# A change to a kernel

A Trainium2 kernel in Tile. Each change is traced through the code before it is run; then its result is given, and at the end why.

## The inputs

From the reference program:

~~~python
kernel_name = 'mk_recurrent_d1_jaxref_r4_5720d6'
~~~

The reference program's inputs, by name, type and shape:

~~~text
L0_attn_x: float32 [2, 2048, 256]
L0_attn_Ws: float32 [16, 256]
L0_attn_bs: float32 [16]
L0_attn_Wi: float32 [16, 256]
L0_attn_bi: float32 [16]
L0_attn_Wo: float32 [256, 16]
L0_attn_bo: float32 [256]
L0_attn_Wg: float32 [256, 256]
L0_attn_bg: float32 [256]
L0_attn_ln_w: float32 [256]
L0_attn_ln_b: float32 [256]
L0_attn_A: float32 [16, 16]
L0_ffn_input_ids: int32 [2, 128]
L0_ffn_gate_w: float32 [16, 256]
L0_ffn_gate_b: float32 [16]
L0_ffn_w13: float32 [16, 256, 256]
L0_ffn_w2: float32 [16, 256, 128]
L0_ffn_w13_s: float32 [256, 256]
L0_ffn_w2_s: float32 [256, 128]
~~~

## The kernel

This version passes the check below.

~~~python
from contextlib import ExitStack
import concourse.bass as bass
import concourse.tile as tile
from concourse import mybir
from concourse.masks import make_identity, make_upper_triangular
from concourse._compat import with_exitstack
F32 = mybir.dt.float32
F16 = mybir.dt.float16
I32 = mybir.dt.int32
U32 = mybir.dt.uint32
AF = mybir.ActivationFunctionType
ALU = mybir.AluOpType
AX = mybir.AxisListType
LN_EPS = 1e-5
TOPK = 4
ROUTE_SCALE = 2.5
WARM = (8, 1)
OTHERS = (1, 1)
RANKING = (0, 3)
PACES = (0.8, 0.6, 0.6)
NPACE = (0.5, 0.9)
FPACE = (0.9, 0.8)
RPACE = (0.8, 0.4)
BY_DVE = (0, 1, 1, 0)
SPACE = 0.5
RSQRT_GUESS = 1597463007.0
@with_exitstack
def kernel_body(
    ctx: ExitStack,
    tc: tile.TileContext,
    x: bass.AP,
    WsT: bass.AP,
    bs: bass.AP,
    WiT: bass.AP,
    bi: bass.AP,
    WoT: bass.AP,
    bo: bass.AP,
    WgT: bass.AP,
    bg: bass.AP,
    ln_w: bass.AP,
    ln_b: bass.AP,
    AT: bass.AP,
    gwT: bass.AP,
    gb: bass.AP,
    w13T: bass.AP,
    w2T: bass.AP,
    w13sT: bass.AP,
    w2sT: bass.AP,
    out: bass.AP,
):
    nc = tc.nc
    B, S, D = x.shape
    N = AT.shape[0]
    E = gwT.shape[1]
    I = w2T.shape[1]
    P = 128
    NC = D // P
    NG = 4
    J = B * S // (NG * P)
    L = 32
    LATE = 12
    CH = P * J // L
    T = 2 * P
    STARTS = (0, J, 20, 28)
    JT = [b - a for a, b in zip(STARTS, STARTS[1:] + (NG * J,))]
    RP = [jt * P for jt in JT]
    OPEN = (True, True, False, False)
    NT = [jt * TOPK for jt in JT]
    MT = [24, 36, 20, 8]
    PARTS = range(len(JT))
    TAKES = [h > 0 and OPEN[h - 1] for h in PARTS]
    LEAST = [max(0, NT[h] - (E - 1) - (E if TAKES[h] else 0)) for h in PARTS]
    WHOLE = [sum(NT[:h]) + E * h for h in PARTS]
    LASTS = [WHOLE[h] + NT[h] for h in PARTS]
    JM, NM = max(JT), max(NT)
    FETCH = ((9, 7, 0, 1), (9, 0, 1, 2, 3, 7))
    ONE = N
    assert B == 2 and NC == 2 and I == P and J == 8 and N == 16 and max(RP) <= 4096
    const = ctx.enter_context(tc.tile_pool(name="const", bufs=1))
    keep = ctx.enter_context(tc.tile_pool(name="keep", bufs=4))
    work = ctx.enter_context(tc.tile_pool(name="work", bufs=2))
    small = ctx.enter_context(tc.tile_pool(name="small", bufs=1))
    ps_gu = ctx.enter_context(tc.tile_pool(name="ps_gu", bufs=2, space=bass.MemoryType.PSUM))
    ps_y = ctx.enter_context(tc.tile_pool(name="ps_y", bufs=2, space=bass.MemoryType.PSUM))
    ps_t = ctx.enter_context(tc.tile_pool(name="ps_t", bufs=2, space=bass.MemoryType.PSUM))
    ps_r = ctx.enter_context(tc.tile_pool(name="ps_r", bufs=1, space=bass.MemoryType.PSUM))
    ps_b = ctx.enter_context(tc.tile_pool(name="ps_b", bufs=1, space=bass.MemoryType.PSUM))
    dram = ctx.enter_context(tc.tile_pool(name="dram", bufs=1, space=bass.MemoryType.DRAM))
    ctx.enter_context(tc.manual_schedule())
    def quarter(t, g):
        half = S // 2
        return t[g // 2, (g % 2) * half : (g % 2 + 1) * half, :].rearrange("(p j) d -> p j d", j=J)
    def place(g, j):
        i = g * J + j
        h = max(h for h in PARTS if STARTS[h] <= i)
        return h, i - STARTS[h]
    def within(g, j0, j1):
        while j0 < j1:
            h, at = place(g, j0)
            j2 = min(j1, j0 + JT[h] - at)
            yield h, at, j0, j2
            j0 = j2
    xs = dram.tile([(LASTS[-1] + E) * P, D], F32, tag="xs", name="xs")
    ys = dram.tile([(LASTS[-1] + E) * P, D], F32, tag="ys", name="ys")
    scattered = {h: [] for h in PARTS}
    def rows_to(t, h):
        return t[0 : (LASTS[h] + E) * P, :]
    def pair_of(rows, t):
        return rows.rearrange("(t p) d -> p t d", p=P)[:, t : t + 2, :]
    def one_of(rows, t):
        return rows[t * P : (t + 1) * P, :]
    xn = {}
    def home(shape, name, *keys):
        at = PLACES[keys]
        return keep.tile(shape, F32, tag=f"big{at}", name=name, bufs=1)
    PLACES = {("xn", g): g for g in range(NG)}
    PLACES.update({("xnT", g): NG + g for g in range(NG)})
    PLACES.update({("gate", 0): 2 * NG, ("gate", 1): NG, ("gate", 2): NG + 1, ("gate", 3): NG + 2})
    PLACES.update({("oh", h): 2 * NG + 1 for h in PARTS})
    def load_x(g):
        xn[g] = home([P, J, D], f"xn_{g}", "xn", g)
        for j in range(0, J, 2):
            nc.sync.dma_start(out=xn[g][:, j : j + 2, :], in_=quarter(x, g)[:, j : j + 2, :])
    warm = const.tile([P, 1], F32, name="warm")
    nc.vector.memset(warm, 0.0)
    nc.scalar.activation(warm, warm, AF.Silu)
    load_x(0)
    gw = const.tile([P, NC, E], F32, name="gw")
    nc.scalar.dma_start(out=gw, in_=gwT.rearrange("(c p) e -> p c e", p=P))
    gbb = const.tile([P, E], F32, name="gbb")
    nc.scalar.dma_start(out=gbb, in_=gb.broadcast_to([P, E]))
    lnw = const.tile([P, NC, 1], F32, name="lnw")
    nc.scalar.dma_start(out=lnw, in_=ln_w.rearrange("(c p) o -> p c o", p=P))
    wsw = const.tile([P, NC, N], F32, name="wsw")
    nc.scalar.dma_start(out=wsw, in_=WsT.rearrange("(c p) n -> p c n", p=P))
    wiw = const.tile([P, NC, N], F32, name="wiw")
    nc.scalar.dma_start(out=wiw, in_=WiT.rearrange("(c p) n -> p c n", p=P))
    lnb = const.tile([P, NC, 1], F32, name="lnb")
    nc.scalar.dma_start(out=lnb, in_=ln_b.rearrange("(c p) o -> p c o", p=P))
    wg = const.tile([P, NC, D], F32, name="wg")
    nc.scalar.dma_start(out=wg, in_=WgT.rearrange("(c p) e -> p c e", p=P))
    brow = work.tile([1, D + 2 * N], F32, tag="yt", name="brow")
    nc.scalar.dma_start(out=brow[:, 0:D], in_=bg)
    nc.scalar.dma_start(out=brow[:, D : D + N], in_=bs)
    nc.scalar.dma_start(out=brow[:, D + N : D + 2 * N], in_=bi)
    gin = const.tile([P, NC, E + N], F32, name="gin")
    ident = const.tile([P, P], F32, name="ident")
    make_identity(nc, ident)
    ones = const.tile([P, P], F32, name="ones")
    nc.gpsimd.memset(ones, 1.0)
    iota_e = const.tile([P, E, JM], F16, name="iota_e")
    nc.gpsimd.iota(iota_e, pattern=[[1, E], [0, JM]], base=0, channel_multiplier=0,
                   allow_small_or_imprecise_dtypes=True)
    iota_p = const.tile([P, 1], F32, name="iota_p")
    nc.gpsimd.iota(iota_p, pattern=[[1, 1]], base=0, channel_multiplier=1,
                   allow_small_or_imprecise_dtypes=True)
    before = const.tile([P, P], F32, name="before")
    make_upper_triangular(nc, before, diag=False)
    going = {}
    for n in sorted(set(JT)):
        going[n] = const.tile([P, E, n], F16, name=f"going_{n}")
        nc.gpsimd.memset(going[n], 1.0)
        nc.gpsimd.memset(going[n][:, :, 0:1], 0.0)
    u_tok = const.tile([P, J, NG, 32], F32, name="u_tok")
    nc.gpsimd.memset(u_tok, 0.0)
    nc.gpsimd.memset(u_tok[:, :, :, ONE : ONE + 1], 40.0)
    a_bd = const.tile([P, P], F32, name="a_bd")
    nc.gpsimd.memset(a_bd, 0.0)
    h_in = const.tile([P, CH], F32, name="h_in")
    nc.gpsimd.memset(h_in, 0.0)
    tick = const.tile([1, 1], F32, name="tick")
    bcat = const.tile([P, D + N], F32, name="bcat")
    w13s = const.tile([P, NC, 2 * I], F32, name="w13s")
    w2s = const.tile([P, D], F32, name="w2s")
    w13 = const.tile([P, E, NC, 2 * I], F32, name="w13")
    w2 = const.tile([P, E, D], F32, name="w2")
    wob = const.tile([P, D], F32, name="wob")
    def load_shared():
        nc.sync.dma_start(out=w13s, in_=w13sT.rearrange("(c p) f -> p c f", p=P))
        nc.sync.dma_start(out=w2s, in_=w2sT)
    def load_experts():
        for e in range(0, E, 4):
            for c in range(NC):
                nc.sync.dma_start(
                    out=w13[:, e : e + 4, c, :],
                    in_=w13T[e : e + 4, c * P : (c + 1) * P, :].rearrange("e p f -> p e f"),
                )
            nc.sync.dma_start(
                out=w2[:, e : e + 4, :], in_=w2T[e : e + 4].rearrange("e p f -> p e f")
            )
    def load_others():
        for g in range(NG):
            nc.sync.dma_start(out=a_bd[32 * g : 32 * g + N, 32 * g : 32 * g + N], in_=AT)
            nc.sync.dma_start(out=wob[32 * g : 32 * g + N, :], in_=WoT)
            nc.sync.dma_start(out=wob[32 * g + ONE : 32 * g + ONE + 1, :], in_=bo)
    def input_weights():
        nc.vector.tensor_copy(gin[:, :, 0:E], gw)
        nc.vector.tensor_add(wsw, wsw, wiw)
        for c in range(NC):
            nc.vector.tensor_scalar_mul(gin[:, c, E : E + N], wsw[:, c, :], lnw[:, c, :])
    def weights():
        nc.vector.tensor_add(brow[:, D : D + N], brow[:, D : D + N], brow[:, D + N : D + 2 * N])
        lnb_r = work.tile([P, NC, P], F32, tag="yt", name="lnb_r")
        for c in range(NC):
            nc.scalar.activation(lnb_r[:, c, :], ones, AF.Copy, scale=lnb[:, c, :])
        yield 0.6
        pb = ps_t.tile([P, 512], F32, tag="xt", name="pb")
        for rhs, w, at in ((wg, D, 0), (wsw, N, D)):
            for c in range(NC):
                nc.tensor.matmul(
                    pb[:, at : at + w], lhsT=lnb_r[:, c, :], rhs=rhs[:, c, :],
                    start=(c == 0), stop=False,
                )
            nc.tensor.matmul(
                pb[:, at : at + w], lhsT=ones[0:1, :], rhs=brow[:, at : at + w],
                start=False, stop=True,
            )
        nc.scalar.copy(bcat, pb[:, 0 : D + N])
        for c in range(NC):
            nc.scalar.activation(wg[:, c, :], wg[:, c, :], AF.Copy, scale=lnw[:, c, :])
        yield 1.0
    gate, hhs, sc, rs2, xnT = {}, {}, {}, {}, {}
    def rsqrt(rs, v, h):
        bits = small.tile(list(v.shape), I32, tag="bits", name="bits")
        t = small.tile(list(v.shape), F32, tag="t", name="t")
        nc.vector.tensor_single_scalar(bits, v.bitcast(I32), 1, op=ALU.logical_shift_right)
        nc.vector.tensor_scalar_mul(h, v, -0.5)
        nc.vector.tensor_scalar(rs.bitcast(I32), bits, -1.0, RSQRT_GUESS, ALU.mult, ALU.add)
        for _ in range(3):
            yield 0.5
            nc.vector.tensor_mul(t, rs, rs)
            nc.vector.tensor_mul(t, t, h)
            nc.vector.scalar_tensor_tensor(rs, t, 1.5, rs, ALU.add, ALU.mult)
        yield 0.2
    def norms(segs, hurry=False):
        tiles = [(g, j) for g, j0, j1 in segs for j in range(j0, j1)]
        n, name = len(tiles), "_".join(f"{g}{j0}" for g, j0, _ in segs)
        st = small.tile([P, n, 6], F32, tag="st", name=f"st_{name}")
        mv = small.tile([P, n, 2], F32, tag="mv", name=f"mv_{name}")
        for i, (g, j) in enumerate(tiles):
            nc.vector.bn_stats(st[:, i, :], xn[g][:, j, :])
            nc.vector.bn_aggr(mv[:, i, :], st[:, i, :])
            if i % 2:
                yield 1.1
        v = small.tile([P, 2, n], F32, tag="v", name=f"v_{name}")
        h = small.tile([P, 2, n], F32, tag="h", name=f"h_{name}")
        rs = small.tile([P, 2, n], F32, tag="rs", name=f"rs_{name}", bufs=4)
        i = 0
        for g, j0, j1 in segs:
            rs2[g, j0, j1] = rs[:, 1, i : i + j1 - j0]
            for j in range(j0, j1):
                rs2[g, j] = rs[:, 1, i : i + 1]
                i += 1
        def second():
            nc.vector.reciprocal(v[:, 1, :], v[:, 0, :])
            nc.vector.tensor_mul(v[:, 1, :], v[:, 1, :], mv[:, :, 1])
            nc.vector.tensor_scalar_add(v[:, 1, :], v[:, 1, :], LN_EPS)
        nc.vector.tensor_scalar_add(v[:, 0, :], mv[:, :, 1], LN_EPS)
        if hurry:
            yield from rsqrt(rs[:, 0, :], v[:, 0, :], h[:, 0, :])
        else:
            second()
            yield from rsqrt(rs, v, h)
            shift = small.tile([P, n], F32, tag="shift", name=f"shift_{name}")
            nc.vector.scalar_tensor_tensor(
                shift, mv[:, :, 0], -1.0, rs[:, 0, :], ALU.mult, ALU.mult
            )
        for i, (g, j) in enumerate(tiles):
            if hurry or i % 2:
                nc.vector.tensor_scalar(
                    xn[g][:, j, :], xn[g][:, j, :], mv[:, i, 0:1], rs[:, 0, i : i + 1],
                    ALU.subtract, ALU.mult,
                )
            else:
                nc.scalar.activation(
                    xn[g][:, j, :], xn[g][:, j, :], AF.Identity,
                    bias=shift[:, i : i + 1], scale=rs[:, 0, i : i + 1],
                )
            if i % 2:
                yield 0.7
        if hurry:
            input_weights()
            second()
            yield from rsqrt(rs[:, 1, :], v[:, 1, :], h[:, 1, :])
    def turn_x(g, jj):
        pt = ps_t.tile([P, NC, T], F32, tag="xt", name=f"pt_{g}_{jj}")
        for c in range(NC):
            for b in range(2):
                nc.tensor.transpose(
                    pt[:, c, b * P : (b + 1) * P], xn[g][:, jj + b, c * P : (c + 1) * P], ident
                )
        nc.scalar.copy(xnT[g][:, jj // 2], pt)
    def scores_of(h, at, n):
        if h not in sc:
            sc[h] = small.tile([P, JT[h], E], F32, tag=f"sc{h}", name=f"sc_{h}")
        return sc[h][:, at : at + n, :]
    inputs_of, fronted = {}, set()
    def front(g, j0=0, j1=J):
        pg = ps_b.tile([P, J, E + N], F32, tag="tab", name=f"pg_{g}_{j0}")
        if g not in xnT:
            xnT[g] = home([P, J // 2, NC, T], f"xnT_{g}", "xnT", g)
        turn_x(g, j0)
        yield 0.5
        if g == 0:
            for jj in range(j0, j1, 2):
                if jj + 2 < j1:
                    turn_x(g, jj + 2)
                    yield 0.5
                for b in range(2):
                    for c in range(NC):
                        nc.tensor.matmul(
                            pg[:, jj + b, :], lhsT=xnT[g][:, jj // 2, c, b * P : (b + 1) * P],
                            rhs=gin[:, c, :], start=(c == 0), stop=(c == NC - 1),
                        )
                yield 0.4
            got = pg.rearrange("p (q b) n -> p q b n", b=2)
        else:
            for jj in range(j0 + 2, j1, 2):
                turn_x(g, jj)
                yield 0.5
            W = E + N
            up = pg.rearrange("p j n -> p (j n)")
            for c in range(NC):
                for q in range(J // 2):
                    nc.tensor.matmul(
                        up[q * W : (q + 1) * W, :], lhsT=gin[:, c, :], rhs=xnT[g][:, q, c, :],
                        start=(c == 0), stop=(c == NC - 1),
                    )
            sT = work.tile([P, 2, P], F32, tag="hh", name=f"sT_{g}")
            nc.scalar.copy(sT, up.rearrange("p (b t) -> p b t", b=2))
            yield 1.0
            ps = ps_t.tile([P, 2, J // 2, W], F32, tag="xt", name=f"ps_{g}")
            for b in range(2):
                nc.tensor.transpose(ps[:, b].rearrange("p q n -> p (q n)"), sT[:, b, :], ident)
            got = ps.rearrange("p b q n -> p q b n")
        for h, at, a, b in within(g, j0, j1):
            nc.scalar.activation(
                scores_of(h, at, b - a).rearrange("p (q b) n -> p q b n", b=2),
                got[:, a // 2 : b // 2, :, 0:E], AF.Tanh, scale=0.5,
            )
        if g == 0:
            us = small.tile([P, J, N], F32, tag="us", name="us")
            nc.scalar.copy(us.rearrange("p (q b) n -> p q b n", b=2), got[:, :, :, E : E + N])
            inputs_of[0] = us.rearrange("p (q b) n -> p q b n", b=2)
        else:
            inputs_of[g] = got[:, :, :, E : E + N]
            inputs(g)
        fronted.add(g)
        yield 0.6
    def inputs(g):
        u = u_tok[:, :, g, 0:N]
        nc.vector.tensor_mul(
            u.rearrange("p (q b) n -> p q b n", b=2), inputs_of[g],
            rs2[g, 0, J].rearrange("p (q b) -> p q b", b=2).unsqueeze(3).broadcast_to([P, J // 2, 2, N]),
        )
        nc.vector.tensor_add(
            u, u, bcat[:, D : D + N].unsqueeze(1).broadcast_to([P, J, N])
        )
    def project(g, early=False, j0=0, j1=J):
        if g not in gate:
            gate[g] = home([P, J, D], f"gate_{g}", "gate", g)
            hhs[g] = keep.tile([P, J * P], F32, tag="hhs", name=f"hhs_{g}")
        xT = {j: xnT[g][:, j // 2] for j in range(j0, j1, 2)}
        for j in range(j0, j1, 2):
            for b in range(2):
                pc = ps_y.tile([P, 512], F32, tag="y", name=f"pc_{g}_{j}_{b}")
                for c in range(NC):
                    nc.tensor.matmul(
                        pc[:, 0:D], lhsT=xT[j][:, c, b * P : (b + 1) * P], rhs=wg[:, c, :],
                        start=(c == 0), stop=(c == NC - 1),
                    )
                if early:
                    nc.scalar.copy(gate[g][:, j + b, :], pc[:, 0:D])
                yield 0.9
                if not early:
                    biased(g, j + b, pc[:, 0:D])
            hh = hhs[g][:, j * P : (j + 2) * P]
            for i in range(2):
                gu = ps_gu.tile([P, 512], F32, tag="gu", name=f"gus_{g}_{j}_{i}")
                for c in range(NC):
                    nc.tensor.matmul(
                        gu[:, 0:T], lhsT=w13s[:, c, i * I : (i + 1) * I], rhs=xT[j][:, c, :],
                        start=(c == 0), stop=(c == NC - 1),
                    )
                if i == 0:
                    nc.scalar.activation(hh, gu[:, 0:T], AF.Silu)
                yield 0.9
            nc.vector.tensor_mul(hh, gu[:, 0:T], hh)
            if not early:
                opened(g, j)
            yield 0.8
    def biased(g, j, v):
        nc.vector.scalar_tensor_tensor(
            gate[g][:, j, :], v, rs2[g, j], bcat[:, 0:D], ALU.mult, ALU.add
        )
    def opened(g, j):
        nc.scalar.activation(
            gate[g][:, j : j + 2, :], gate[g][:, j : j + 2, :], AF.Tanh, scale=0.5
        )
    def late(g, j0, j1):
        for j in range(j0, j1, 2):
            for b in range(2):
                biased(g, j + b, gate[g][:, j + b, :])
            opened(g, j)
            yield 1.0
    wk, texp, rows_at, i8, over = {}, {}, {}, {}, {}
    odd = const.tile([1, len(JT) + 1], F32, name="odd")
    routed, placed = set(), set()
    iota_e1 = const.tile([P, E], F32, name="iota_e1")
    nc.gpsimd.iota(iota_e1, pattern=[[P, E]], base=0, channel_multiplier=0,
                   allow_small_or_imprecise_dtypes=True)
    def moved(ins, h):
        for k in PARTS:
            tc.declare_no_dep(ins, group=f"moves{k}", reason="rows differ")
            if k < h:
                tc.declare_no_dep(ins, group=f"loads{k}", reason="rows of other parts")
        tc.add_to_no_dep_group(f"moves{h}", ins)
        nc.gpsimd.memset(tick, 0.0)
    def fill(t0, t1, source):
        n = source.shape[1] // D
        for t in range(t0, t1, n):
            m = min(n, t1 - t)
            nc.sync.dma_start(
                out=xs[t * P : (t + m) * P, :].rearrange("(p t) d -> p (t d)", t=m),
                in_=source[:, 0 : m * D],
            )
    def fill_part(h, source=None):
        source = xn[0].rearrange("p j d -> p (j d)") if source is None else source
        fill(WHOLE[h] + LEAST[h], WHOLE[h] + NT[h] + E, source)
    def fill_results(h):
        for t in range(MT[h], NT[h], 2):
            nc.sync.dma_start(out=pair_of(ys, WHOLE[h] + t), in_=xn[0][:, 0:2, :])
            yield 1.0
    def best(g):
        for h, at, a, b in within(g, 0, J):
            n = b - a
            s = sc[h][:, at : at + n, :]
            if h not in i8:
                i8[h] = small.tile([P, JT[h], 8], U32, tag=f"i8{h}", name=f"i8_{h}")
            nc.vector.tensor_scalar(s, s, 0.5, 0.5, ALU.mult, ALU.add)
            bia = small.tile([P, J, E], F32, tag="bia", name=f"bia_{g}_{a}")
            m8 = small.tile([P, J, 8], F32, tag="m8", name=f"m8_{g}_{a}")
            nc.vector.tensor_add(bia[:, 0:n], s, gbb.unsqueeze(1).broadcast_to([P, n, E]))
            yield 0.4
            for j in range(0, n, 4):
                for jj in range(j, min(j + 4, n)):
                    nc.vector.max(m8[:, jj, :], bia[:, jj, :])
                for jj in range(j, min(j + 4, n)):
                    nc.vector.max_index(i8[h][:, at + jj, :], m8[:, jj, :], bia[:, jj, :])
                yield 1.0
    sums_of = {}
    def route(h, whole=True):
        s, jt, ntile = sc[h], JT[h], NT[h]
        f8 = small.tile([P, TOPK, jt], F16, tag="f8", name=f"f8_{h}")
        nc.vector.tensor_copy(f8, i8[h][:, :, 0:TOPK].rearrange("p j k -> p k j"))
        both = home([P, (TOPK * 3 + 3) * E * jt // 2], f"oh_{h}", "oh", h)
        tmp = both[:, 0 : TOPK * E * jt].rearrange("p (k e j) -> p k e j", k=TOPK, e=E)
        halves = both[:, TOPK * E * jt :].bitcast(F16).rearrange("p (k e j) -> p k e j", k=TOPK + 3, e=E)
        oh, half, mask = halves[:, 0:TOPK], halves[:, TOPK : TOPK + 2], halves[:, TOPK + 2]
        nc.vector.tensor_tensor(
            oh, f8.unsqueeze(2).broadcast_to([P, TOPK, E, jt]),
            iota_e[:, :, 0:jt].unsqueeze(1).broadcast_to([P, TOPK, E, jt]), ALU.is_equal,
        )
        yield 0.05 * jt
        nc.vector.tensor_add(half, oh[:, 0:2], oh[:, 2:4])
        nc.vector.tensor_add(mask, half[:, 0], half[:, 1])
        yield 0.05 * jt
        rows = small.tile([P, E], F32, tag="rows", name=f"rows_{h}")
        nc.vector.tensor_reduce(rows, mask, AX.X, ALU.add)
        if h > 1:
            yield 0.1
        pr = ps_t.tile([P, 512], F32, tag="xt", name=f"pr_{h}")
        nc.tensor.matmul(pr[:, 0:E], lhsT=before, rhs=rows, start=True, stop=True)
        nc.tensor.matmul(pr[:, E : 2 * E], lhsT=ones, rhs=rows, start=True, stop=True)
        pos = small.tile([P, E, jt], F32, tag="r1", name=f"pos_{h}")
        nc.vector.tensor_tensor_scan(
            pos.rearrange("p e j -> p (e j)"), going[jt].rearrange("p e j -> p (e j)"),
            mask.rearrange("p e j -> p (e j)"), 0.0, ALU.mult, ALU.add,
        )
        am = small.tile([P, E], F32, tag="am", name=f"am_{h}")
        took = P if TAKES[h] else 0
        if took:
            nc.vector.tensor_add(am, pr[:, E : 2 * E], over[h - 1])
            nc.vector.tensor_scalar(am, am, -float(P), 0.0, ALU.add, ALU.max)
        else:
            nc.vector.tensor_copy(am, pr[:, E : 2 * E])
        ci = small.tile([P, E], I32, tag="ci", name=f"ci_{h}")
        nc.vector.tensor_copy(ci, am)
        nc.vector.tensor_single_scalar(ci, ci, P.bit_length() - 1, op=ALU.logical_shift_right)
        nt = small.tile([P, E], F32, tag="nt", name=f"nt_{h}")
        nc.vector.tensor_copy(nt, ci)
        end = small.tile([P, 1, E], F32, tag="end", name=f"end_{h}")
        nc.vector.tensor_tensor_scan(end[:, 0, :], ones[:, 0:E], nt, 0.0, ALU.mult, ALU.add)
        if OPEN[h]:
            over[h] = small.tile([P, E], F32, tag="over", name=f"over_{h}", bufs=2)
            nc.vector.scalar_tensor_tensor(over[h], nt, -float(P), am, ALU.mult, ALU.add)
        off = small.tile([P, E, 1], F32, tag="off", name=f"off_{h}")
        if took:
            nc.vector.scalar_tensor_tensor(
                off[:, :, 0], pr[:, 0:E], -1.0, over[h - 1], ALU.add, ALU.add
            )
        else:
            nc.vector.tensor_scalar_add(off[:, :, 0], pr[:, 0:E], -1.0)
        wide = [P, E, jt]
        nc.vector.tensor_add(pos, pos, off.broadcast_to(wide))
        yield 1.2
        beyond, inside = tmp[:, 0], tmp[:, 1]
        first_of_last = small.tile([P, E, 1], F32, tag="fol", name=f"fol_{h}")
        nc.vector.tensor_scalar(
            first_of_last[:, :, 0], nt, float(P), float(took), ALU.mult, ALU.add
        )
        nc.vector.tensor_sub(beyond, pos, first_of_last.broadcast_to(wide))
        step = small.tile([P, E, 1], F32, tag="step", name=f"step_{h}")
        nc.vector.scalar_tensor_tensor(
            step[:, :, 0], end[:, 0, :], -float(P), iota_e1, ALU.mult, ALU.add
        )
        nc.vector.tensor_scalar_add(step[:, :, 0], step[:, :, 0], float(NT[h] * P))
        nc.vector.scalar_tensor_tensor(
            beyond, beyond, 0.0, step.broadcast_to(wide), ALU.is_ge, ALU.mult
        )
        enter = small.tile([P, E, 1], F32, tag="enter", name=f"enter_{h}")
        nc.vector.tensor_sub(enter[:, :, 0], end[:, 0, :], nt)
        if took:
            nc.vector.scalar_tensor_tensor(
                enter[:, :, 0], enter[:, :, 0], float(P), iota_e1, ALU.mult, ALU.subtract
            )
            nc.vector.tensor_scalar_add(
                enter[:, :, 0], enter[:, :, 0], float((WHOLE[h] - LASTS[h - 1] - 1) * P)
            )
            nc.vector.scalar_tensor_tensor(
                inside, pos, float(P), enter.broadcast_to(wide), ALU.is_ge, ALU.mult
            )
            nc.vector.tensor_add(beyond, beyond, inside)
            nc.vector.scalar_tensor_tensor(
                pos, pos, float(LASTS[h - 1] * P), iota_e1.unsqueeze(2).broadcast_to(wide),
                ALU.add, ALU.add,
            )
        else:
            nc.vector.tensor_scalar(
                enter[:, :, 0], enter[:, :, 0], float(P), float(WHOLE[h] * P), ALU.mult, ALU.add
            )
            nc.vector.tensor_add(pos, pos, enter.broadcast_to(wide))
        nc.vector.tensor_add(pos, pos, beyond)
        yield 1.2
        nc.vector.tensor_mul(tmp, oh, pos.unsqueeze(1).broadcast_to([P, TOPK, E, jt]))
        yield 0.07 * jt
        sf = small.tile([P, jt * TOPK], F32, tag="sf", name=f"sf_{h}")
        nc.vector.tensor_reduce(
            sf.rearrange("p (j k) -> p j k", k=TOPK), tmp.rearrange("p k e j -> p j k e"),
            AX.X, ALU.add,
        )
        rows_at[h] = keep.tile([P, jt * TOPK], I32, tag="rows_at", name=f"rows_at_{h}", bufs=len(PARTS))
        nc.vector.tensor_copy(rows_at[h], sf)
        placed.add(h)
        yield 0.1 * jt
        te = small.tile([P, E], F32, tag="te", name=f"te_{h}")
        nc.vector.tensor_tensor(te, iota_p.broadcast_to([P, E]), end[:, 0, :], ALU.is_ge)
        tf = small.tile([P, 1], F32, tag="tf", name=f"tf_{h}")
        nc.vector.tensor_reduce(tf, te, AX.X, ALU.add)
        if h > 1:
            yield 0.1
        pe = ps_t.tile([P, 512], F32, tag="xt", name=f"pe_{h}")
        nc.tensor.matmul(pe[0:1, 0:ntile], lhsT=tf, rhs=ident[:, 0:ntile], start=True, stop=True)
        texp[h] = keep.tile([1, ntile], I32, tag="texp", name=f"texp_{h}", bufs=len(PARTS))
        nc.vector.tensor_scalar_min(texp[h], pe[0:1, 0:ntile], float(E - 1))
        nc.vector.tensor_scalar(
            odd[:, h : h + 1], end[0:1, 0, E - 1 : E], -float(MT[h]), 0.0, ALU.add, ALU.max
        )
        yield 1.0
        routed.add(h)
        sums_of[h] = tmp, oh
        if whole:
            yield from shares(h)
    def shares(h):
        s, jt, (tmp, oh) = sc[h], JT[h], sums_of[h]
        wk[h] = keep.tile([P, jt, TOPK], F32, tag=f"wk{h}", name=f"wk_{h}", bufs=1)
        turned = small.tile([P, E, jt], F32, tag="r1", name=f"turned_{h}")
        nc.scalar.copy(turned, s.rearrange("p j e -> p e j"))
        nc.vector.tensor_mul(tmp, oh, turned.unsqueeze(1).broadcast_to([P, TOPK, E, jt]))
        yield 0.07 * jt
        nc.vector.tensor_reduce(wk[h], tmp.rearrange("p k e j -> p j k e"), AX.X, ALU.add)
        den = small.tile([P, jt], F32, tag="den", name=f"den_{h}")
        nc.vector.tensor_reduce(den, wk[h], AX.X, ALU.add)
        nc.vector.reciprocal(den, den)
        nc.vector.tensor_scalar_mul(den, den, ROUTE_SCALE)
        nc.vector.tensor_mul(wk[h], wk[h], den.unsqueeze(2).broadcast_to([P, jt, TOPK]))
        yield 0.07 * jt + 0.4
    U = u_tok.rearrange("p j g n -> p j (g n)")
    H = const.tile([P, J, P], F32, name="H")
    end1 = const.tile([P, CH], F32, name="end1")
    miss = const.tile([P, 1], F32, name="miss")
    odd_sum = const.tile([1, 1], F32, name="odd_sum")
    n_odd = const.tile([1, 1], I32, name="n_odd")
    per = P // CH
    def at(t, s):
        return t[:, s % J, s // J :: per]
    def run(first):
        for s in range(LATE if first else 0, L):
            if first and s == LATE:
                nc.scalar.activation(at(H, s), at(U, s), AF.Tanh)
                yield 1.0
                continue
            pr = ps_r.tile([P, CH], F32, tag="rec", name="pr")
            nc.tensor.matmul(
                pr, lhsT=a_bd, rhs=(h_in if s == 0 else at(H, s - 1)), start=True, stop=True
            )
            hs = small.tile([P, CH], F32, tag="hs", name="hs", bufs=2)
            nc.vector.tensor_add(hs, pr, at(U, s))
            nc.scalar.activation(at(H, s), hs, AF.Tanh)
            yield 1.0
    def hand_on():
        end = at(H, L - 1)
        nc.vector.tensor_copy(h_in[:, 1:CH], end[:, 0 : CH - 1])
        for g in (1, 3):
            nc.vector.tensor_copy(
                h_in[32 * g : 32 * (g + 1), 0:1], end[32 * (g - 1) : 32 * g, CH - 1 : CH]
            )
    def recurrence():
        for jj in range(0, J, 4):
            pu = (ps_b if jj else ps_r).tile(
                [P, 512], F32, tag="tab" if jj else "rec", name=f"pu_{jj}"
            )
            for j in range(jj, jj + 4):
                nc.tensor.transpose(pu[:, (j - jj) * P : (j - jj + 1) * P], U[:, j, :], ident)
            nc.vector.tensor_copy(U[:, jj : jj + 4, :], pu.rearrange("p (j t) -> p j t", j=4))
            yield 1.0
        yield from run(True)
        hand_on()
        nc.vector.tensor_copy(end1, at(H, L - 1))
        yield 1.0
        yield from run(False)
        ne = small.tile([P, CH], F32, tag="ne", name="ne")
        nc.vector.tensor_tensor(ne, end1, at(H, L - 1), ALU.not_equal)
        nc.vector.tensor_reduce(miss, ne, AX.X, ALU.add)
        pn = ps_r.tile([P, CH], F32, tag="rec", name="pn")
        nc.tensor.matmul(pn[0:1, 0:1], lhsT=miss, rhs=ones[:, 0:1], start=True, stop=True)
        nc.vector.tensor_copy(odd[:, len(JT) :], pn[0:1, 0:1])
        yield 1.0
    PE = [mybir.EngineType.PE]
    AHEAD = 8
    pairs, starts, ready = [], {}, {}
    for h in PARTS:
        starts[h] = len(pairs)
        if TAKES[h]:
            pairs += [(h, LASTS[h - 1] + e, None, e) for e in range(0, E, 2)]
            ready[h - 1] = len(pairs)
        pairs += [(h, WHOLE[h] + t, t, None) for t in range(0, MT[h], 2)]
        if not OPEN[h]:
            pairs += [(h, LASTS[h] + e, None, e) for e in range(0, E, 2)]
            ready[h] = len(pairs)
    eid, xrow, xT, gus, hid, yrow = {}, {}, {}, {}, {}, {}
    ACT, DVE = [mybir.EngineType.Activation], [mybir.EngineType.DVE]
    def experts_of(numbers, engines=PE):
        _, got = nc.values_load_multi_w_load_instructions(
            numbers, engines=engines, min_val=0, max_val=E - 1,
            skip_runtime_bounds_check_because="a sum of comparisons, at most E - 1",
        )
        return got if isinstance(got, (list, tuple)) else [got]
    def send(h):
        for i in range(JT[h]):
            g, j = divmod(STARTS[h] + i, J)
            for k in range(TOPK):
                ins = nc.gpsimd.indirect_dma_start(
                    out=rows_to(xs, h), in_=xn[g][:, j, :], in_offset=None,
                    out_offset=bass.IndirectOffsetOnAxis(
                        ap=rows_at[h][:, TOPK * i + k : TOPK * i + k + 1], axis=0
                    ),
                )
                scattered[h].append(ins.ins)
                moved(ins.ins, h)
    def fetch(h, i, k, rows):
        nc.gpsimd.indirect_dma_start(
            out=rows, out_offset=None, in_=rows_to(ys, h),
            in_offset=bass.IndirectOffsetOnAxis(
                ap=rows_at[h][:, TOPK * i + k : TOPK * i + k + 1], axis=0
            ),
        )
    def after_all_sent(ins, h):
        for k in PARTS:
            if k > h:
                tc.declare_no_dep(ins.ins, group=f"moves{k}", reason="rows of other parts")
        tc.add_to_no_dep_group(f"loads{h}", ins.ins)
        for sins in scattered[h] + (scattered[h - 1] if TAKES[h] else []):
            tc.add_manual_dep(
                ins.ins, sins.name,
                mybir.DependencyInfo(mybir.DependencyClass.Sync, mybir.DependencyReason.DATA),
                reason="all rows of the part are in their slots",
            )
    def load_pair(n):
        h, t = pairs[n][:2]
        xrow[n] = work.tile([P, 2, D], F32, tag="xrow", name=f"xrow_{n}", bufs=3)
        ins = nc.sync.dma_start(
            out=xrow[n].rearrange("p i d -> p (i d)"), in_=pair_of(xs, t)
        )
        after_all_sent(ins, h)
    def store_pair(n):
        h, t = pairs[n][:2]
        nc.sync.dma_start(
            out=pair_of(ys, t), in_=yrow[n].rearrange("p i d -> p (i d)")
        )
    def turn_in(n):
        pt = ps_t.tile([P, NC, 2, P], F32, tag="xt", name=f"xt_{n}")
        for c in range(NC):
            for i in range(2):
                nc.tensor.transpose(pt[:, c, i, :], xrow[n][:, i, c * P : (c + 1) * P], ident)
        xT[n] = work.tile([P, NC, 2, P], F32, tag="xT", name=f"xT_{n}")
        nc.scalar.copy(xT[n], pt)
    w1, of_copy = {}, {}
    def weights_a(n):
        weights_of(n, 0)
    def weights_b(n):
        weights_of(n, 1)
    def weights_of(n, i):
        h, _, t, e = pairs[n]
        if t is not None and t % AHEAD == 0:
            m = min(AHEAD, MT[h] - t)
            got = experts_of(texp[h][0:1, t + i : t + m : 2], DVE if i and BY_DVE[h] else ACT)
            for j, value in enumerate(got):
                of_copy[h, t + 2 * j + i] = value
        w1[n, i] = work.tile([P, NC, 2 * I], F32, tag="w1", name=f"w1_{n}_{i}", bufs=3)
        at = slice(e + i, e + i + 1) if t is None else bass.ds(of_copy[h, t + i], 1)
        own = w13[:, at, :, :].rearrange("p e c f -> p (e c f)")
        to = w1[n, i].rearrange("p c f -> p (c f)")
        if i and BY_DVE[h]:
            nc.vector.tensor_copy(to, own)
        else:
            nc.scalar.copy(to, own)
    def first(n):
        gus[n] = ps_gu.tile([P, 2, 2, P], F32, tag="gu", name=f"gu_{n}")
        first_of(n, 0)
    def first_of(n, i):
        for f in range(2):
            for c in range(NC):
                nc.tensor.matmul(
                    gus[n][:, f, i, :], lhsT=w1[n, i][:, c, f * I : (f + 1) * I],
                    rhs=xT[n][:, c, i, :], start=(c == 0), stop=(c == NC - 1),
                )
    def first_too(n):
        first_of(n, 1)
        hid[n] = work.tile([P, 2, P], F32, tag="hh", name=f"hh_{n}")
        nc.scalar.activation(hid[n], gus[n][:, 0], AF.Silu)
    def times(n):
        nc.vector.tensor_mul(hid[n], gus[n][:, 1], hid[n])
    def second(n):
        h, _, t, e = pairs[n]
        if t is not None and t % AHEAD == 0:
            m = min(AHEAD, MT[h] - t)
            for i, value in enumerate(experts_of(texp[h][0:1, t : t + m])):
                eid[h, t + i] = value
        y = ps_y.tile([P, 2, D], F32, tag="y", name=f"y_{n}")
        for i in range(2):
            nc.tensor.matmul(
                y[:, i, :], lhsT=hid[n][:, i, :],
                rhs=w2[:, slice(e + i, e + i + 1) if t is None else bass.ds(eid[h, t + i], 1), :],
                start=True, stop=True,
            )
        yrow[n] = work.tile([P, 2, D], F32, tag="yrow", name=f"yrow_{n}")
        nc.scalar.copy(yrow[n], y)
    def rest(h):
        for t in range(MT[h], NT[h]):
            e = experts_of(texp[h][0:1, t : t + 1])[0]
            xr = small.tile([P, D], F32, tag="r1", name=f"r_row_{h}_{t}")
            after_all_sent(nc.sync.dma_start(out=xr, in_=one_of(xs, WHOLE[h] + t)), h)
            pt = ps_r.tile([P, NC, P], F32, tag="rec", name=f"r_xt_{h}_{t}")
            for c in range(NC):
                nc.tensor.transpose(pt[:, c, :], xr[:, c * P : (c + 1) * P], ident)
            xt = small.tile([P, NC, P], F32, tag="r2", name=f"r_t_{h}_{t}")
            nc.scalar.copy(xt, pt)
            gu = ps_r.tile([P, 2 * I], F32, tag="rec", name=f"r_gu_{h}_{t}")
            for c in range(NC):
                nc.tensor.matmul(
                    gu, lhsT=xt[:, c, :], rhs=w13[:, bass.ds(e, 1), c, :],
                    start=(c == 0), stop=(c == NC - 1),
                )
            hh = small.tile([P, D], F32, tag="r1", name=f"r_hh_{h}_{t}")
            nc.scalar.activation(hh[:, 0:I], gu[:, 0:I], AF.Silu)
            nc.vector.tensor_mul(hh[:, 0:I], gu[:, I : 2 * I], hh[:, 0:I])
            ph = ps_r.tile([P, P], F32, tag="rec", name=f"r_ph_{h}_{t}")
            nc.tensor.transpose(ph, hh[:, 0:I], ident)
            hT = small.tile([P, NC, P], F32, tag="r2", name=f"r_hT_{h}_{t}")
            nc.vector.tensor_copy(hT[:, 0, :], ph)
            y = ps_r.tile([P, D], F32, tag="rec", name=f"r_y_{h}_{t}")
            nc.tensor.matmul(
                y, lhsT=hT[:, 0, :], rhs=w2[:, bass.ds(e, 1), :], start=True, stop=True
            )
            yr = small.tile([P, D], F32, tag="r1", name=f"r_yr_{h}_{t}")
            nc.vector.tensor_copy(yr, y)
            nc.sync.dma_start(out=one_of(ys, WHOLE[h] + t), in_=yr)
    def exceptions():
        nc.vector.tensor_reduce(odd_sum, odd, AX.X, ALU.add)
        nc.vector.tensor_copy(n_odd, odd_sum)
        yield 0.5
        r = nc.values_load(
            n_odd[0:1, 0:1], min_val=0, max_val=P * CH + sum(NT),
            skip_runtime_bounds_check_because="comparisons and tiles beyond the usual number",
        )
        with tc.If(r > 0):
            with tc.For_i(0, 2 * CH, 1):
                hand_on()
                all_of(run(False))
            for h in PARTS:
                rest(h)
        yield 1.0
    def gated(*gs, j0=0, j1=J):
        for j in range(j0, j1, 2):
            po = {
                g: (ps_b if g == gs[0] else ps_r).tile(
                    [P, 2, D], F32, tag="tab" if g == gs[0] else "rec", name=f"po_{g}_{j}"
                ) for g in gs
            }
            for b in range(2):
                for g in gs:
                    nc.tensor.matmul(
                        po[g][:, b, :], lhsT=H[32 * g : 32 * g + ONE + 1, j + b, :],
                        rhs=wob[32 * g : 32 * g + ONE + 1, :], start=True, stop=True,
                    )
            yield 0.9
            for g in gs:
                o = gate[g][:, j : j + 2, :]
                nc.vector.scalar_tensor_tensor(o, o, 1.0, po[g], ALU.add, ALU.mult)
                yield 0.6
                nc.vector.scalar_tensor_tensor(o, o, 0.5, xn[g][:, j : j + 2, :], ALU.mult, ALU.add)
                yield 0.6
    def tiles_of(h):
        return [divmod(i, J) for i in range(STARTS[h], STARTS[h] + JT[h], 2)]
    fetched = {}
    def fetch_rows(h, n):
        at = FETCH[h > 0][n % len(FETCH[h > 0])]
        fetched[h, n] = keep.tile([P, 2, TOPK, D], F32, tag=f"big{at}", name=f"y4_{h}_{n}", bufs=1)
        for b in range(2):
            for k in range(TOPK):
                fetch(h, 2 * n + b, k, fetched[h, n][:, b, k, :])
    def diagonals(h, at):
        dg = keep.tile([P, JT[h], TOPK, P], F32, tag=f"big{at}", name=f"dg_{h}", bufs=1)
        for j in range(JT[h]):
            for k in range(TOPK):
                nc.scalar.activation(dg[:, j, k, :], ident, AF.Copy, scale=wk[h][:, j, k : k + 1])
        return dg
    def finish(h, dg=None):
        tiles = tiles_of(h)
        xr, yt = {}, {}
        DEPTH = len(FETCH[h > 0])
        def load(n):
            if n < len(tiles):
                fetch_rows(h, n)
        def load_x2(n):
            g, j = tiles[n]
            xr[n] = work.tile([P, 2, D], F32, tag="xr", name=f"xr_{g}_{j}", bufs=3)
            nc.sync.dma_start(out=xr[n], in_=quarter(x, g)[:, j : j + 2, :])
        def last(n):
            g, j = tiles[n]
            nc.vector.tensor_mul(yt[n], gate[g][:, j : j + 2, :], yt[n])
            nc.vector.tensor_add(xr[n], yt[n], xr[n])
            nc.sync.dma_start(out=quarter(out, g)[:, j : j + 2, :], in_=xr[n])
        for n in range(2):
            load_x2(n)
        for n in range(DEPTH):
            load(n)
        yield 0.1
        for n, (g, j) in enumerate(tiles):
            yt[n] = work.tile([P, 2, D], F32, tag="yt", name=f"yt_{g}_{j}")
            py = (ps_gu if dg is not None else ps_y).tile(
                [P, 2, D], F32, tag="y" if dg is None else "gu", name=f"ysh_{g}_{j}"
            )
            for b in range(2):
                nc.tensor.matmul(
                    py[:, b, :], lhsT=hhs[g][:, (j + b) * P : (j + b + 1) * P], rhs=w2s,
                    start=True, stop=dg is None,
                )
                if dg is not None:
                    for k in range(TOPK):
                        nc.tensor.matmul(
                            py[:, b, :], lhsT=dg[:, 2 * n + b, k, :], rhs=fetched[h, n][:, b, k, :],
                            start=False, stop=(k == TOPK - 1),
                        )
            yield 0.9
            for b in range(0 if dg is not None else 2):
                for k in range(TOPK):
                    nc.vector.scalar_tensor_tensor(
                        yt[n][:, b, :], fetched[h, n][:, b, k, :], wk[h][:, 2 * n + b, k : k + 1],
                        py[:, b, :] if k == 0 else yt[n][:, b, :], ALU.mult, ALU.add,
                    )
                    if k % 2:
                        yield 1.0
            nc.scalar.activation(yt[n], yt[n] if dg is None else py, AF.Silu)
            yield 0.4
            load(n + DEPTH)
            if n > 0:
                last(n - 1)
                if n + 1 < len(tiles):
                    load_x2(n + 1)
            yield 1.2
        last(len(tiles) - 1)
        yield 1.2
    def chain(*parts):
        for part in parts:
            yield from part
    def in_turn(*parts):
        parts = list(parts)
        while parts:
            for part in list(parts):
                got = next(part, None)
                if got is None:
                    parts.remove(part)
                else:
                    yield got
    def all_of(part):
        for _ in part:
            pass
    LEAD = 2
    LAG = 3
    load_shared()
    load_x(1)
    fill_part(0, u_tok.rearrange("p j g n -> p (j g n)"))
    load_x(2)
    load_x(3)
    load_others()
    all_of(norms([(0, 0, J)], True))
    load_experts()
    fill_part(1)
    def busy(n):
        pw = ps_gu.tile([P, 512], F32, tag="gu", name="pw")
        for _ in range(n):
            nc.tensor.matmul(
                pw, lhsT=ident, rhs=u_tok[:, 0:4, :, :].rearrange("p j g n -> p (j g n)"),
                start=True, stop=True,
            )
    busy(WARM[0])
    all_of(front(0))
    begin = weights()
    next(begin)
    early = project(0, True)
    for n, _ in enumerate(chain(best(0), route(0, False))):
        if n == 0:
            all_of(begin)
            busy(WARM[1])
        if n > 5:
            next(early, None)
    send(0)
    def when_fronted(g):
        while g not in fronted:
            yield None
    others = chain(early, when_fronted(1), project(1, True), when_fronted(2), project(2, True))
    for n, _ in enumerate(chain(
        norms([(1, 0, J), (2, 0, J)]), shares(0), front(1), front(2), best(1), best(2),
    )):
        for _ in range(OTHERS[n > 20]):
            next(others, None)
    for n, _ in enumerate(route(1, False)):
        for _ in range(RANKING[0] if n < 2 else RANKING[1]):
            next(others, None)
    send(1)
    now = [0]
    done = {""}
    def mark(name):
        done.add(name)
        return
        yield
    def after(name, slot=0):
        while name not in done or now[0] < slot:
            yield None
    class Lane:
        def __init__(self, *parts):
            self.part, self.pace, self.credit, self.over = chain(*parts), 1.0, 0.0, False
        def gap(self):
            self.credit = min(self.credit + self.pace, 2.5)
            while self.credit > 0 and not self.over:
                got = next(self.part, "over")
                if got == "over":
                    self.over = True
                elif got is None:
                    break
                elif isinstance(got, tuple):
                    self.pace = got[0]
                else:
                    self.credit -= got
    def pace(v):
        yield (v,)
    def inputs_0():
        inputs(0)
        yield 0.5
    def rest_of(part):
        for got in part:
            yield got and 0.9
    def behind(h):
        fill_part(h)
        return
        yield
    def sending(h):
        send(h)
        return
        yield
    norming = Lane(pace(NPACE[0]), norms([(3, 0, J)]), mark("n3"))
    fronting = Lane(pace(FPACE[0]), after("n3"), front(3), mark("f3"))
    routing = Lane(
        pace(RPACE[0]), shares(1), inputs_0(), after("f3"), best(3), mark("u"), behind(2), route(2), sending(2),
        behind(3), route(3), sending(3), mark("2"), late(0, 0, J), late(1, 0, J), late(2, 0, J), mark("l0"),
    )
    filling = Lane(
        pace(PACES[0]), rest_of(others), mark("p1"), after("f3"), project(3), mark("p3"),
    )
    closing = Lane(
        pace(PACES[1]), after("p1"), after("rec"), after("l0"),
        after("filled"), exceptions(), gated(0, 1), pace(PACES[2]), after("", ready[0] + LAG), finish(0), after("p3"), pace(PACES[1]), gated(2, 3), mark("gated"), pace(PACES[2]),
        *(part for h in PARTS[1:-1] for part in (after("", ready[h] + LAG + 1), finish(h))), mark("end"),
    )
    stepping = Lane(pace(SPACE), after("u"), recurrence(), mark("rec"))
    spare = Lane(pace(0.4), *(fill_results(h) for h in PARTS), mark("filled"))
    lanes = [norming, fronting, routing, filling, closing, stepping, spare]
    def gaps(n):
        for _ in range(n):
            for lane in lanes:
                lane.gap()
    for n in range(len(pairs) + LAG):
        now[0] = n
        while n + LEAD < len(pairs) and not scattered[pairs[n + LEAD][0]]:
            routing.gap()
        if 0 <= n - LAG:
            store_pair(n - LAG)
        for m in range(0 if n == 0 else n + LEAD, min(n + LEAD + 1, len(pairs))):
            load_pair(m)
        for stages in (
            ((turn_in, 0), (times, 2), (weights_a, 0)), ((first, 1),), ((weights_b, 0), (first_too, 1)), ((second, 2),)
        ):
            for stage, lag in stages:
                if 0 <= n - lag < len(pairs):
                    stage(n - lag)
            gaps(1)
    while not closing.over:
        now[0] += 1
        gaps(1)
    all_of(finish(PARTS[-1], diagonals(PARTS[-1], 4)))
_OUTS = [((2, 2048, 256), "float32")]
def kernel(**inputs):
    import numpy as _np
    import concourse.bacc as _bacc
    import concourse.tile as _tile
    from concourse import mybir as _mybir
    from concourse.bass_utils import run_bass_kernel_spmd as _run
    def arr(name):
        return _np.asarray(inputs[name])
    laid = {
        "x": arr("L0_attn_x"),
        "WsT": arr("L0_attn_Ws").T,
        "bs": arr("L0_attn_bs")[None, :],
        "WiT": arr("L0_attn_Wi").T,
        "bi": arr("L0_attn_bi")[None, :],
        "WoT": arr("L0_attn_Wo").T,
        "bo": arr("L0_attn_bo")[None, :],
        "WgT": arr("L0_attn_Wg").T,
        "bg": arr("L0_attn_bg")[None, :],
        "ln_w": arr("L0_attn_ln_w")[:, None],
        "ln_b": arr("L0_attn_ln_b")[:, None],
        "AT": arr("L0_attn_A").T,
        "gwT": arr("L0_ffn_gate_w").T,
        "gb": arr("L0_ffn_gate_b")[None, :],
        "w13T": arr("L0_ffn_w13").transpose(0, 2, 1),
        "w2T": arr("L0_ffn_w2").transpose(0, 2, 1),
        "w13sT": arr("L0_ffn_w13_s").T,
        "w2sT": arr("L0_ffn_w2_s").T,
    }
    nc = _bacc.Bacc("TRN2", target_bir_lowering=False, num_devices=1)
    arrays, args = {}, []
    for name, v in laid.items():
        a = _np.ascontiguousarray(v)
        arrays[f"in_{name}_dram"] = a
        args.append(nc.dram_tensor(f"in_{name}_dram", a.shape, _mybir.dt.from_np(a.dtype), kind="ExternalInput").ap())
    for i, (shape, dtype) in enumerate(_OUTS):
        dt = _mybir.dt.from_np(_np.dtype(dtype))
        args.append(nc.dram_tensor(f"out_{i}_dram", shape, dt, kind="ExternalOutput").ap())
    with _tile.TileContext(nc) as tc:
        kernel_body(tc, *args)
    r = _run(nc, [arrays], core_ids=[0])
    got = tuple(r.results[0][f"out_{i}_dram"] for i in range(len(_OUTS)))
    return got[0]
~~~

## The check

Each version is built for the chip and then run in the instruction-level simulator with its race detector on. The run must end, and the outputs must be finite and agree with the reference within bounds. A version can fail by a data race, a semaphore race, a deadlock, NaN or inf, wrong values, a read of memory that it has not written, or a refusal by the build. The simulator fills memory that was never written with NaN and refuses most reads of bytes that still belong to an earlier tile. Tile gives a tile its slot at its first write; tiles of one tag take their slots in the order in which the code first writes them, while other ready work may be reordered; a deadlock over slots is found when the kernel is built. The race detector takes semaphore waits and drains, with what follows from them, as order. Queue order serves between TensorE's matmuls and transposes, except in the row-tile case below; on another engine it does not order a compute instruction's write after an earlier compute instruction's read, whatever the distance. It also counts as data races, when nothing orders them, two engines on one PSUM bank and 32-partition quadrant, reads included; two matmuls from different row tiles of one tiling mode into one bank and quadrant; and two Pool instructions in which different Q7 cores both read or both write the same 16 partitions, the cores being counted from each operand's start partition. A wait on an engine's compute instruction covers its earlier compute instructions. Most reads of SBUF or PSUM bytes last written under another tensor's name are refused, padding included.

## Change 1, to the kernel above

~~~diff
--- before.py
+++ after.py
@@ -16,7 +16,7 @@
 ROUTE_SCALE = 2.5
 WARM = (8, 1)
 OTHERS = (1, 1)
-RANKING = (0, 3)
+RANKING = (2, 3)
 PACES = (0.8, 0.6, 0.6)
 NPACE = (0.5, 0.9)
 FPACE = (0.9, 0.8)
@@ -376,7 +376,9 @@
                     biased(g, j + b, pc[:, 0:D])
             hh = hhs[g][:, j * P : (j + 2) * P]
             for i in range(2):
-                gu = ps_gu.tile([P, 512], F32, tag="gu", name=f"gus_{g}_{j}_{i}")
+                gu = (ps_b if i else ps_gu).tile(
+                    [P, 512], F32, tag="tab" if i else "gu", name=f"gus_{g}_{j}_{i}"
+                )
                 for c in range(NC):
                     nc.tensor.matmul(
                         gu[:, 0:T], lhsT=w13s[:, c, i * I : (i + 1) * I], rhs=xT[j][:, c, :],
~~~

### Trace

1. The diff, hunk by hunk.
 - `RANKING = (2, 3)`: during `route(1, False)` the generator `others` advances twice in trips 0 and 1, where it advanced zero times before.
 - `project`: the `i == 1` tile `gus_…_1` moves from `ps_gu`/"gu" (bufs=2) to `ps_b`/"tab" (bufs=1). Other "tab" users are `pg` in `front`, `pu_4` in `recurrence`, and `po` of `gs[0]` in `gated`. The shape [P, 512] F32 is 2 KiB, one bank.

2. Space and legality. "tab" already holds `pu_4` at [P, 512], so the slot does not grow. The matmul writes one bank, and `nc.vector.tensor_mul(hh, gu[:, 0:T], hh)` has one PSUM input, which the PSUM page allows. Nothing here fails.

3. Lifetime of the moved tile. The `i == 1` matmuls are followed by `yield 0.9`, and only the next step issues the `tensor_mul` that frees the slot. Question: can another "tab" tile be written inside that yield, with a dependent VectorE instruction ahead of the `tensor_mul`?

4. Before the main loop. `all_of(front(0))` runs alone. `best(0)` and `route(0)` give 10 trips, so `n > 5` advances `early` four times, leaving a `gu` unread. Trip 0 of the next loop reads it. That loop has 20 (norms) + 2 + 6 + 6 + 3 + 4 = 41 trips. Project 0 ends its yields at trip 15. `pg_1` is written at trip 26, while `others` waits in `when_fronted(1)`. Project 1 starts at trip 27, writes its `gu` at 30 and reads it at 31; `pg_2` comes at 32. No overlap.

5. `route(1, False)` has 7 trips: 2+2+3·5 = 19 advances. Project 1 had used 14 of 20, so 6 finish it and 13 go into project 2. Seven remain. Routing writes no "tab" tile, so the `RANKING` hunk is harmless by itself.

6. Main-loop lanes, counting gaps from 1. Filling starts with credit 1.0 and pace 0.8; the seven steps at 0.9 are over by gap 8, and then it waits on "f3". Norming costs 4·1.1 + 1.7 + 4·0.7 = 8.9. Credit 1.0 + 0.5(k−1) exceeds it at k = 17, so "n3" falls at gap 17. Fronting has credit 2.5: four steps of 0.5 and the `pg_3` step in gap 17, the last step in gap 18, "f3" in gap 19. Project 2 is over by then, so `pg_3` meets no open `gu`.

7. Gap 19, filling with credit 2.5 enters `project(3)`: first `pc` (1.6 left), second `pc` (0.7), `gu` 0 with Silu (−0.2). Routing with 2.5 runs `best(3)`: 0.4, 1.0, 0.4, 1.0, ending at −0.3.

8. Gap 20. Routing reaches 0.5, finishes `best(3)` and marks "u". Filling reaches 0.6 and issues the `i == 1` matmuls into "tab", ending at −0.3 with the tile unread. Stepping comes later in `lanes`; it has credit 2.5 and passes `after("u")`. It issues `pu_0` in `ps_r` (1.5 left), then `pu_4` in `ps_b` "tab" (0.5), all in the same gap.

9. Those `pu_4` transposes need the only "tab" slot, held by `gus_3_0_1` until its `tensor_mul`. In the same segment stepping emits `nc.vector.tensor_copy(U[:, jj : jj + 4, :], ...)`. Filling emits `tensor_mul` only at gap 21. In code order on VectorE the copy precedes the multiply. Thus copy waits for transposes, transposes wait for the slot, and its release waits for a multiply behind the copy. The Trainium skill's page on PSUM calls the VectorE queue strict FIFO. `tc.manual_schedule()` points to the written order being kept, though its effect is not printed.

10. Remaining place: `gated(0, 1)` follows "rec", over fifty steps at pace 0.5, long after project 3 (17.6 of cost at 0.8 per gap). No second overlap. Before the change this `gu` used `ps_gu`, separate from `pu_4`, so the loop did not exist.

11. Weighing: no race or unwritten read appears; Tile orders slot reuse. The cycle at gap 20 is the first and only fault. It would dissolve only if the scheduler hoisted the multiply over the copy on VectorE. The forecast is a deadlock over the "tab" slot, found at build.

Verdict before the run: it deadlocks (chance of passing: 18 in 100).

### Result

The version deadlocked.

~~~text
DeadlockException: Deadlock detected!
Tile pu_4_1578 (needed by I-1579, InstMatmult from kernel.py::626) is waiting for a slot of tag 'tab' of pool 'ps_b' (bufs=1); all of that tag's slots are held by gus_3_0_1_1569.
If the tiles on a line above must be live at the same time, raise bufs= for their tag or give some of them another tag.
  line 1073, in kernel: with _tile.TileContext(nc) as tc:
~~~

## Trying a fix

Steps 8 and 9 found it: pu_4_1578, whose transpose is I-1579, waits for 'tab' (ps_b, bufs=1), held by gus_3_0_1_1569. Project's move set it off. Putting both pu tiles in "rec" keeps the move; their copies come before the next pu or pr write.

~~~diff
--- before.py
+++ after.py
@@ -620,7 +620,5 @@
     def recurrence():
         for jj in range(0, J, 4):
-            pu = (ps_b if jj else ps_r).tile(
-                [P, 512], F32, tag="tab" if jj else "rec", name=f"pu_{jj}"
-            )
+            pu = ps_r.tile([P, 512], F32, tag="rec", name=f"pu_{jj}")
             for j in range(jj, jj + 4):
                 nc.tensor.transpose(pu[:, (j - jj) * P : (j - jj + 1) * P], U[:, j, :], ident)
~~~

The pu_4 tile now waits only for the copy out of pu_0, already written in code. The "rec" slot holds one [P, 512] bank already, so PSUM does not grow. Project 3 ends near gap 41, while gated waits for over fifty recurrence steps at pace 0.5, so po meets no open gus tile. The remaining risk is a miscounted lane where a "tab" tile is still unread. Chance of passing: 91 in 100.

The patched version passed the check.

The run confirms that with `pu_4` in "rec" the build orders and the outputs agree. It does not show which instruction closed the cycle, and the patched version was not run on a chip. The patch cures the fault and keeps both parts of the change. It gives up only the possible overlap of filling `pu_4` while `pu_0` is still being copied out. No other "tab" user needs mending. The try's gap count is off: by the lane arithmetic the last multiply of project 3 comes at gap 37 and "p3" at gap 38, not near gap 41. That is still well before `gated` starts.

## Why change 1 failed

The rule that decides the case is that a tile gets its slot at its first write, so where all slots of its tag are held, the release it waits for must not stand behind work that depends on that write. The slot rule comes from the check's text; the Trainium skill's PSUM page calls the VectorE queue strict FIFO, which keeps the order that the queue is given. That the build gives it the copy before the multiply is inferred from the code order and `tc.manual_schedule()`. Before the change the tile sat in `ps_gu`, apart from `pu_4`.

On a chip. The build stops while the instructions are being ordered, so no program exists and nothing reaches a chip.

The trace in hindsight. Steps 7 and 8 decided it, and they hold. The recounts agree: 10 and 41 trips, 19 advances leaving seven, "n3" at gap 17, "f3" at gap 19, 2.8 for `best(3)`. Step 9 rested partly on the effect of `tc.manual_schedule()`, which is not printed; the failure shows that nothing rescued the multiply, though the message does not name the copy in the cycle. Step 5's finding that `RANKING` is harmless and step 10's finding of no second overlap fit the patched version, which keeps `(2, 3)` and the moved tile.

To carry over. When a tile moves to another tag inside a generator that yields between its write and its last read, check every other lane that can first-write that tag during the yield while all its slots are held. Where the written order is kept, as `tc.manual_schedule()` points to here, the build deadlocks if the releasing read comes, on its own engine or through others, after work that depends on that first write.
